# A change to a kernel

A Trainium2 kernel in Tile for eight cores. Each change is traced through the code before it is run; then its result is given, and at the end why.

## The inputs

From the reference program:

~~~python
kernel_name = 'mk_xattn_seq_d1_seqx_r4_2646a0'
~~~

The reference program's inputs, by name, type and shape, before any split over the cores:

~~~text
x: bfloat16 [2, 1024, 256]
ctx_1024: bfloat16 [2, 77, 256]
L0_xattn_sa_wq: bfloat16 [256, 256]
L0_xattn_sa_bq: bfloat16 [256]
L0_xattn_sa_wk: bfloat16 [256, 256]
L0_xattn_sa_bk: bfloat16 [256]
L0_xattn_sa_wv: bfloat16 [256, 256]
L0_xattn_sa_bv: bfloat16 [256]
L0_xattn_sa_wo: bfloat16 [256, 256]
L0_xattn_sa_bo: bfloat16 [256]
L0_xattn_ca_wq: bfloat16 [256, 256]
L0_xattn_ca_bq: bfloat16 [256]
L0_xattn_ca_wk: bfloat16 [256, 256]
L0_xattn_ca_bk: bfloat16 [256]
L0_xattn_ca_wv: bfloat16 [256, 256]
L0_xattn_ca_bv: bfloat16 [256]
L0_xattn_ca_wo: bfloat16 [256, 256]
L0_xattn_ca_bo: bfloat16 [256]
L0_xattn_ln1_g: bfloat16 [256]
L0_xattn_ln1_b: bfloat16 [256]
L0_xattn_ln2_g: bfloat16 [256]
L0_xattn_ln2_b: bfloat16 [256]
L0_xattn_ln3_g: bfloat16 [256]
L0_xattn_ln3_b: bfloat16 [256]
L0_xattn_router_w: bfloat16 [256, 8]
L0_xattn_router_b: bfloat16 [8]
L0_xattn_e_w1: bfloat16 [8, 256, 1024]
L0_xattn_e_b1: bfloat16 [8, 1024]
L0_xattn_e_w2: bfloat16 [8, 1024, 256]
L0_xattn_e_b2: bfloat16 [8, 256]
~~~

## The kernel

This version passes the check below. Lines that stand in the diff are not repeated here, as marked.

~~~python
import numpy as np
import ml_dtypes
import concourse.bass as bass
import concourse.tile as tile
from concourse import mybir
BF = mybir.dt.bfloat16
F32 = mybir.dt.float32
U32 = mybir.dt.uint32
AF = mybir.ActivationFunctionType
ALU = mybir.AluOpType
D, H, HD, FF, E = 256, 16, 16, 1024, 8
SK = 77
CAP = 64
NEG = -1.0e30
def input_shard_spec():
    return {
        "x": ("core_a", None, None),
        "ctx_1024": ("core_a", None, None),
    }
def _tables():
    p = np.arange(128)
    cols = {}
    cols["i32"] = (p[:, None] == np.arange(32)[None, :]).astype(np.float32)
    cols["tri"] = (p[:, None] < p[None, :]).astype(np.float32) + 128.0 * np.eye(128)
    cols["iota"] = np.tile(128 + np.arange(CAP)[None, :], (128, 1))
    ind = np.zeros((128, 8, CAP))
    for f in range(8):
        ind[f, f, :] = 1.0
    cols["ind"] = ind.reshape(128, 8 * CAP)
    cols["mask8"] = np.where(p[:, None] // 16 == np.arange(8)[None, :], 0.25, 0.0)
    off, parts, o = {}, [], 0
    for k, v in cols.items():
        off[k] = (o, o + v.shape[1])
        o += v.shape[1]
        parts.append(v)
    tab = np.concatenate(parts, axis=1).astype(ml_dtypes.bfloat16)
    k = np.arange(128)
    msk = np.stack(
        [
            np.where((p[:, None] < 32) & (k[None, :] > 4 * p[:, None] + r), NEG, 0.0)
            for r in range(4)
        ]
    ).astype(ml_dtypes.bfloat16)
    return tab, off, msk, np.eye(128).astype(ml_dtypes.bfloat16)
def kernel(tc, ins, outs):
    nc = tc.nc
    I = {k.replace("L0_xattn_", ""): v[tuple(slice(None) for _ in v.shape)] for k, v in ins.items()}
    out = outs[0][:, :, :]
    tab_np, off, msk_np, id_np = _tables()
# ... lines 50 to 67 stand in the diff
        r_pe = nc.tensor.partition_id() % 4
# ... lines 69 to 82 stand in the diff
            i = CN.index(name)
            with nc.allow_non_contiguous_dma(reason="small bias columns"):
                eng.dma_start(out=cols[:, 2 * i : 2 * i + 2], in_=I[name].rearrange("(k p) -> p k", p=128))
# ... lines 86 to 157 stand in the diff
        wu = pbig()
        for i in range(6):
            nc.tensor.matmul(wu[:, i % 2, :], zer[:, 0:128], zer[:], start=True, stop=True)
        xT = S([128, 2, 1024], name="xT")
# ... lines 162 to 232 stand in the diff
            on = S([128, H, HD], name="on" + nm)
# ... lines 234 to 259 stand in the diff
            z = S([128, D], name="z" + nm)
# ... lines 261 to 272 stand in the diff
            xn = S([128, D], name="xn" + nm)
            nc.gpsimd.tensor_tensor(xn[:], xg[:], b, ALU.add)
            return xn
        def cross(t, zT):
            nm = f"c{t}"
            q2 = S([128, 2, 128], name="q2" + nm)
            ps = psm([128, 2, 128])
            for m in range(2):
                for k in range(2):
# ... lines 282 to 287 stand in the diff
                for a in range(8):
                    nc.tensor.matmul(Sp[0:SK, a // 4, (a % 4) * 128 : (a % 4 + 1) * 128], K2[:, m, a, :], q2[:, m, :], start=True, stop=True)
# ... lines 290 to 300 stand in the diff
            for k in range(2):
                nc.tensor.matmul(ps[:], zT[:, k, :], F["rw"][:, k, :], start=(k == 0), stop=(k == 1))
            lg = S([128, E], F32, name="lg" + nm)
            nc.vector.tensor_tensor(lg[:], ps[:], F["rb"][:], ALU.add)
            mx = S([128, E], F32, name="mx" + nm)
# ... lines 306 to 311 stand in the diff
            for h in range(2):
# ... lines 313 to 318 stand in the diff
                cs = slice(256 * h, 256 * h + 256)
                for k in range(2):
# ... lines 321 to 330 stand in the diff
            nc.vector.tensor_scalar(den[:], th[:], -1.0, 1.0, ALU.mult, ALU.add)
            rd = S([128, E], F32, name="rd" + nm)
# ... lines 333 to 390 stand in the diff
                cc.remote_dma_broadcast_einops(ev[:], yo[:], remote_sem=recv, repeat="R p f -> S p R f")
# ... lines 392 to 464 stand in the diff
~~~

## The check

Each version is built for the chip and then run in the instruction-level simulator with its race detector on. The run must end, and the outputs must be finite and agree with the reference within bounds. A version can fail by a data race, a semaphore race, a deadlock, NaN or inf, wrong values, a read of memory that it has not written, or a refusal by the build. The simulator fills memory that was never written with NaN and refuses most reads of bytes that still belong to an earlier tile. Tile gives a tile its slot at its first write; tiles of one tag take their slots in the order in which the code first writes them, while other ready work may be reordered; a deadlock over slots is found when the kernel is built.

## Change 1, to the kernel above

~~~diff
--- before.py
+++ after.py
@@ -50,18 +50,21 @@
     tab_d = nc.inline_tensor(tab_np, name="ctab")
     msk_d = nc.inline_tensor(msk_np, name="cmask")
     id_d = nc.inline_tensor(id_np, name="cident")
+    ET = mybir.EngineType
     psS_cm = tc.psum_pool(name="psS", bufs=2)
     with (
         tc.sbuf_pool(name="sb", bufs=1) as sb,
         tc.psum_pool(name="psC", bufs=1) as psC,
+        tc.manual_schedule(engines={ET.PE, ET.Activation, ET.DVE, ET.Pool, ET.SP}),
     ):
         psS = psS_cm.__enter__()
-        def S(shape, dt=BF, name=None):
-            return sb.tile(shape, dt, name=name, tag=name)
+        st, F, W, R = {}, {}, {}, {}
+        def S(shape, dt=BF, name=None, bufs=None):
+            return sb.tile(shape, dt, name=name, tag=name, bufs=bufs)
         def pbig(dt=F32, shape=(128, 2, 512)):
             return psS.tile(list(shape), dt, name="big", tag="big")
-        def pcb():
-            return psC.tile([128, 2, 512], F32, name="cb", tag="cb")
+        def pcb(dt=F32, shape=(128, 2, 512)):
+            return psC.tile(list(shape), dt, name="cb", tag="cb")
         def psm(shape, dt=F32):
             return psC.tile(shape, dt, name="sm", tag="sm")
         r_act = nc.scalar.partition_id() % 4
@@ -69,14 +72,14 @@
         x = I["x"][0]
         x_sb = S([128, 8, D], name="x_sb")
         xv = x.rearrange("(j p) d -> p j d", p=128)
+        identt = S([128, 128], name="ident")
+        ident = identt[:]
         nc.sync.dma_start(out=x_sb[:, 0:4, :], in_=xv[:, 0:4, :])
-        identt = S([128, 128], name="ident")
         nc.scalar.dma_start(out=identt[:], in_=id_d[:, :])
-        ident = identt[:]
         def loadw(eng, name):
             t = S([128, 2, D], name=name)
             eng.dma_start(out=t[:], in_=I[name].rearrange("(k p) n -> p k n", p=128))
-            return t
+            W[name] = t
         cols = S([128, 16], name="cols")
         CN = ["sa_bq", "sa_bk", "ca_bq", "ca_bk", "ln1_g", "ln1_b", "ln2_g", "ln2_b"]
         def loadcol(eng, name):
@@ -86,72 +89,74 @@
         def loadrow(eng, name, n=D):
             t = S([128, n], name=name + "_r")
             eng.dma_start(out=t[:], in_=I[name].unsqueeze(0).broadcast_to([128, n]))
-            return t
-        W, R = {}, {}
-        W["sa_wk"] = loadw(nc.sync, "sa_wk")
-        W["sa_wq"] = loadw(nc.scalar, "sa_wq")
+            R[name] = t
+        loadw(nc.scalar, "sa_wq")
+        loadw(nc.sync, "sa_wk")
+        loadcol(nc.gpsimd, "sa_bq")
         loadcol(nc.gpsimd, "sa_bk")
-        loadcol(nc.gpsimd, "sa_bq")
         tab = S([128, tab_np.shape[1]], name="tab")
-        nc.sync.dma_start(out=tab[:], in_=tab_d[:, :])
         def T(k):
             return tab[:, off[k][0] : off[k][1]]
+        zer = S([128, 512], name="zer")
+        nc.vector.memset(zer[:], 0.0)
+        dum = S([128, 1], F32, name="dum")
+        nc.scalar.activation(dum[:], zer[:, 0:1], AF.Exp)
+        nc.sync.dma_start(out=tab[:], in_=tab_d[:, :])
         mskt = S([128, 128], name="mskt")
         nc.scalar.dma_start(out=mskt[:], in_=msk_d[bass.ds(r_act, 1)][0])
-        W["sa_wv"] = loadw(nc.sync, "sa_wv")
-        R["sa_bv"] = loadrow(nc.gpsimd, "sa_bv")
         nc.sync.dma_start(out=x_sb[:, 4:8, :], in_=xv[:, 4:8, :])
+        loadw(nc.sync, "sa_wv")
+        loadrow(nc.gpsimd, "sa_bv")
         xq = S([128, 2, D], name="xq")
         xqv = x.rearrange("(t p r) d -> r p t d", r=4, t=2)
         nc.scalar.dma_start(out=xq[:], in_=xqv[bass.ds(r_act, 1)][0])
-        W["sa_wo"] = loadw(nc.sync, "sa_wo")
+        loadw(nc.sync, "sa_wo")
         ctx_sb = S([SK, D], name="ctx_sb")
         nc.sync.dma_start(out=ctx_sb[:], in_=I["ctx_1024"][0])
         for n in ["ca_wk", "ca_wv", "ca_wq", "ca_wo"]:
-            W[n] = loadw(nc.sync, n)
-        R["sa_bo"] = loadrow(nc.gpsimd, "sa_bo")
+            loadw(nc.sync, n)
+        V = S([128, 8, H, 17], name="V")
+        V2 = S([SK, H, 17], name="V2")
+        mhalf = S([128, 1], F32, name="mhalf")
+        nc.gpsimd.memset(mhalf[:], -0.5)
+        nc.gpsimd.memset(V[:, :, :, 16:17], 1.0)
+        nc.gpsimd.memset(V2[:, :, 16:17], 1.0)
+        loadrow(nc.gpsimd, "sa_bo")
         for n in ["ca_bk", "ca_bq", "ln1_g", "ln1_b", "ln2_g", "ln2_b"]:
             loadcol(nc.gpsimd, n)
         for n in ["ca_bv", "ln1_g", "ln1_b", "ca_bo", "ln2_g", "ln2_b", "ln3_g", "ln3_b"]:
-            R[n] = loadrow(nc.gpsimd, n)
+            loadrow(nc.gpsimd, n)
         rw = S([128, 2, E], name="rw")
         nc.sync.dma_start(out=rw[:], in_=I["router_w"].rearrange("(k p) n -> p k n", p=128))
-        R["router_b"] = loadrow(nc.sync, "router_b", E)
+        loadrow(nc.sync, "router_b", E)
+        b1s = S([64, 128], name="b1s")
+        nc.sync.dma_start(out=b1s[:], in_=I["e_b1"].rearrange("e (f p) -> (e f) p", p=128))
         w1, w2 = [], []
         for c in range(4):
             a = S([128, 2, 2, FF], name=f"w1_{c}")
             nc.sync.dma_start(out=a[:], in_=I["e_w1"][2 * c : 2 * c + 2].rearrange("e (k p) f -> p e k f", p=128))
             w1.append(a)
-        b1t = S([128, E, 128], name="b1t")
-        nc.vector.memset(b1t[:], 0.0)
-        nc.sync.dma_start(out=b1t[0:8, :, :], in_=I["e_b1"].rearrange("e (f p) -> f e p", p=128))
+        b2t = S([128, 4, D], name="b2t")
+        b2v = I["e_b2"].rearrange("(c h) d -> h c d", h=2)
+        for hh in range(2):
+            nc.sync.dma_start(out=b2t[64 * hh : 64 * hh + 64], in_=b2v[hh].unsqueeze(0).broadcast_to([64, 4, D]))
         for c in range(4):
             b = S([128, 2, 8, D], name=f"w2_{c}")
             nc.sync.dma_start(out=b[:], in_=I["e_w2"][2 * c : 2 * c + 2].rearrange("e (f p) d -> p e f d", p=128))
             w2.append(b)
-        b2t = S([128, 4, D], name="b2t")
-        b2v = I["e_b2"].rearrange("(c h) d -> h c d", h=2)
-        for hh in range(2):
-            nc.sync.dma_start(out=b2t[64 * hh : 64 * hh + 64], in_=b2v[hh].unsqueeze(0).broadcast_to([64, 4, D]))
-        zer = S([128, 512], name="zer")
-        nc.vector.memset(zer[:], 0.0)
-        mhalf = S([128, 1], F32, name="mhalf")
-        nc.gpsimd.memset(mhalf[:], -0.5)
-        V = S([128, 8, H, 17], name="V")
-        nc.gpsimd.memset(V[:, :, :, 16:17], 1.0)
-        V2 = S([SK, H, 17], name="V2")
-        nc.gpsimd.memset(V2[:, :, 16:17], 1.0)
         Pd = {}
-        for d in range(4):
+        for d in range(2):
             for m in range(2):
                 P = S([128, 8, 128], name=f"P{d}_{m}")
                 if d > 0:
-                    nc.gpsimd.memset(P[:, :, 0 : 32 * d], 0.0)
+                    nc.vector.memset(P[:, :, 0 : 32 * d], 0.0)
                 Pd[d, m] = P
+        for d in range(2, 4):
+            P = S([128, 16, 128], name=f"P{d}")
+            nc.vector.memset(P[:, :, 0 : 32 * d], 0.0)
+            Pd[d] = P
         colf = S([128, 16], F32, name="colf")
         mask8 = S([128, 8], F32, name="mask8")
-        nc.vector.tensor_copy(colf[:, 0:4], cols[:, 0:4])
-        nc.vector.tensor_copy(mask8[:], T("mask8"))
         def C(name, k):
             i = 2 * CN.index(name) + k
             return colf[:, i : i + 1]
@@ -162,71 +167,103 @@
         KT = S([128, 2, 1024], name="KT")
         QZ = S([128, 2, 2, 8, 128], name="QZ")
         Qs = S([128, 2, 2, 128], name="Qs")
-        bvb = R["sa_bv"][:].rearrange("p (h e) -> p h e", h=H)
-        def keys_half(hh):
-            ps = pbig(BF, (128, 2, 1024))
+        def x_transpose(hh, ps):
             for k in range(2):
                 for j in range(4):
                     nc.tensor.transpose(ps[:, k, j * 128 : (j + 1) * 128], x_sb[:, 4 * hh + j, k * 128 : (k + 1) * 128], ident)
+                sl = slice(hh * 512, hh * 512 + 512)
+                if k == 0 or hh == 1:
+                    nc.vector.tensor_copy(xT[:, k, sl], ps[:, k, 0:512])
+                else:
+                    nc.scalar.copy(xT[:, k, sl], ps[:, k, 0:512])
+        def key_mm(hh, m, pk):
             sl = slice(hh * 512, hh * 512 + 512)
-            nc.vector.tensor_copy(xT[:, 0, sl], ps[:, 0, 0:512])
-            nc.scalar.copy(xT[:, 1, sl], ps[:, 1, 0:512])
-            pk = pbig()
+            for k in range(2):
+                nc.tensor.matmul(pk[:, m, :], W["sa_wk"][:, k, m * 128 : (m + 1) * 128], xT[:, k, sl], start=(k == 0), stop=(k == 1))
+        def key_ev(hh, m, pk):
+            sl = slice(hh * 512, hh * 512 + 512)
+            if hh == 0:
+                nc.scalar.activation(KT[:, m, sl], pk[:, m, :], AF.Identity, bias=C("sa_bk", m))
+            else:
+                nc.vector.tensor_scalar(KT[:, m, sl], pk[:, m, :], C("sa_bk", m), None, ALU.add)
+        def query_mm(t):
+            ps = psm([128, 2, 128])
             for m in range(2):
                 for k in range(2):
-                    nc.tensor.matmul(pk[:, m, :], W["sa_wk"][:, k, m * 128 : (m + 1) * 128], xT[:, k, sl], start=(k == 0), stop=(k == 1))
-            for m in range(2):
-                nc.scalar.activation(KT[:, m, sl], pk[:, m, :], AF.Identity, bias=C("sa_bk", m))
-        def queries(t):
-            xTr = [xT[:, k, t * 512 : (t + 1) * 512].rearrange("p (q r) -> p r q", r=4)[:, bass.ds(r_pe, 1), :] for k in range(2)]
-            for m in range(2):
-                ps = psm([128, 1, 128])
-                for k in range(2):
-                    nc.tensor.matmul(ps[:], W["sa_wq"][:, k, m * 128 : (m + 1) * 128], xTr[k], start=(k == 0), stop=(k == 1))
-                nc.vector.tensor_scalar(Qs[:, m, t, :], ps[:, 0, :], C("sa_bq", m), None, ALU.add)
-                for a in range(8):
-                    nc.vector.tensor_scalar(QZ[:, m, t, a, :], Qs[:, m, t, :], mask8[:, a : a + 1], None, ALU.mult)
+                    xTr = xT[:, k, t * 512 : (t + 1) * 512].rearrange("p (q r) -> p r q", r=4)[:, bass.ds(r_pe, 1), :]
+                    nc.tensor.matmul(ps[:, m : m + 1, :], W["sa_wq"][:, k, m * 128 : (m + 1) * 128], xTr, start=(k == 0), stop=(k == 1))
+            return ps
+        def query_ev(t, m, ps):
+            nc.vector.tensor_scalar(Qs[:, m, t, :], ps[:, m, :], C("sa_bq", m), None, ALU.add)
+        def query_mask(t, m, eng):
+            for a in range(8):
+                if eng is nc.gpsimd:
+                    eng.tensor_scalar(QZ[:, m, t, a, :], Qs[:, m, t, :], mask8[:, a : a + 1], 1.0, ALU.mult, ALU.mult)
+                else:
+                    eng.tensor_scalar(QZ[:, m, t, a, :], Qs[:, m, t, :], mask8[:, a : a + 1], None, ALU.mult)
         def values(kb2):
             ps = pcb()
             for u in range(2):
                 kb = kb2 * 2 + u
                 for k in range(2):
                     nc.tensor.matmul(ps[:, u, 0:256], xT[:, k, kb * 128 : (kb + 1) * 128], W["sa_wv"][:, k, :], start=(k == 0), stop=(k == 1))
+            bvb = R["sa_bv"][:].rearrange("p (h e) -> p h e", h=H)
             for u in range(2):
                 nc.vector.tensor_tensor(V[:, kb2 * 2 + u, :, 0:16], ps[:, u, 0:256].rearrange("p (h e) -> p h e", h=H), bvb, ALU.add)
-        keys_half(0)
-        queries(0)
-        values(0)
-        values(1)
-        def attn(t, part):
-            if part == 0:
-                acc = psS.tile([128, H, 17], F32, name="acc", tag="acc", bufs=1)
-                nc.tensor.matmul(acc[:], zer[:, 0:128], zer[:, 0:272].rearrange("p (h e) -> p h e", h=H), start=True, stop=False, skip_group_check=True)
-                st["acc", t] = acc
-                kbs = range(0, 4)
-            else:
-                acc = st["acc", t]
-                kbs = range(4, 8)
+        def attn(t):
+            acc = psS.tile([128, H, 17], F32, name="acc", tag="acc", bufs=1)
+            st["acc", t] = acc
             nkb = 4 * t + 4
-            for kb in kbs:
+            groups = []
+            for kb in range(0, nkb):
                 d = kb - 4 * t
+                if d < 2:
+                    groups += [(kb, d, (0,)), (kb, d, (1,))]
+                else:
+                    groups.append((kb, d, (0, 1)))
+            if t == 1:
+                groups = [g for g in groups if g[0] < 4 and g[2] == (0,)] + [g for g in groups if g[0] < 4 and g[2] == (1,)] + groups[8:]
+            def scores(g):
+                kb, d, ms = g
                 n = 128 if d < 0 else 128 - 32 * d
-                for m in range(2):
-                    Sp = pbig()
+                Sp = pbig()
+                i32 = T("i32").unsqueeze(1)
+                if len(ms) == 1:
+                    m = ms[0]
                     for b in range(2):
                         o = Sp[:, b, 0 : 4 * n].rearrange("p (a q) -> p a q", a=4)
                         nc.tensor.matmul(o, KT[:, m, kb * 128 : (kb + 1) * 128], QZ[:, m, t, 4 * b : 4 * b + 4, 128 - n :], start=True, stop=(d < 0))
                         if d >= 0:
-                            i32 = T("i32").unsqueeze(1).broadcast_to([128, 4, 32])
-                            nc.tensor.matmul(o[:, :, 0:32], mskt[:], i32, start=False, stop=True)
+                            nc.tensor.matmul(o[:, :, 0:32], mskt[:], i32.broadcast_to([128, 4, 32]), start=False, stop=True)
+                    src = Sp[:, :, 0 : 4 * n].rearrange("p b (a q) -> p b a q", q=n)
                     P = Pd[d, m] if d >= 0 else S([128, 8, 128], name=f"Pf{kb % 2}_{m}")
-                    nc.scalar.activation(
-                        P[:, :, 128 - n :].rearrange("p (b a) q -> p b a q", b=2),
-                        Sp[:, :, 0 : 4 * n].rearrange("p b (a q) -> p b a q", q=n),
-                        AF.Exp,
-                    )
+                    dst = P[:, :, 128 - n :].rearrange("p (b a) q -> p b a q", b=2)
+                else:
+                    for m in ms:
+                        o = Sp[:, m, 0 : 8 * n].rearrange("p (a q) -> p a q", a=8)
+                        nc.tensor.matmul(o, KT[:, m, kb * 128 : (kb + 1) * 128], QZ[:, m, t, :, 128 - n :], start=True, stop=False)
+                        nc.tensor.matmul(o[:, :, 0:32], mskt[:], i32.broadcast_to([128, 8, 32]), start=False, stop=True)
+                    src = Sp[:, :, 0 : 8 * n].rearrange("p b (a q) -> p b a q", q=n)
+                    P = Pd[d]
+                    dst = P[:, :, 128 - n :].rearrange("p (b a) q -> p b a q", b=2)
+                nc.scalar.activation(dst, src, AF.Exp)
+                return P
+            def pv(g, P):
+                kb, d, ms = g
+                for i, m in enumerate(ms):
                     for a in range(8):
-                        nc.tensor.matmul(acc[:, m * 8 + a, :], P[:, a, :], V[:, kb, m * 8 + a, :], start=False, stop=(kb == nkb - 1), skip_group_check=True)
+                        nc.tensor.matmul(acc[:, m * 8 + a, :], P[:, i * 8 + a, :], V[:, kb, m * 8 + a, :], start=False, stop=(kb == nkb - 1), skip_group_check=True)
+            def cost(g):
+                n = 128 if g[1] < 0 else 128 - 32 * g[1]
+                return (8 * len(g[2]) * n + 61) / 1200.0 + 0.01
+            Ps = [scores(groups[0]), scores(groups[1])]
+            nc.tensor.matmul(acc[:], zer[:, 0:128], zer[:, 0:272].rearrange("p (h e) -> p h e", h=H), start=True, stop=False, skip_group_check=True)
+            yield cost(groups[0]) + 0.3
+            for i, g in enumerate(groups):
+                if i + 2 < len(groups):
+                    Ps.append(scores(groups[i + 2]))
+                pv(g, Ps[i])
+                yield cost(groups[min(i + 1, len(groups) - 1)])
         def norm_proj(acc, wo, res, nm):
             rs = S([128, H], F32, name="rs" + nm)
             nc.vector.reciprocal(rs[:], acc[:, :, 16])
@@ -234,26 +271,26 @@
             for k in range(2):
                 hs = slice(8 * k, 8 * k + 8)
                 nc.vector.tensor_tensor(on[:, hs, :], acc[:, hs, 0:16], rs[:, hs].unsqueeze(2).broadcast_to([128, 8, HD]), ALU.mult)
+            yield 0.9
             ps = psm([128, 2, 128], BF)
             onf = on[:].rearrange("p h e -> p (h e)")
             for k in range(2):
                 nc.tensor.transpose(ps[:, k, :], onf[:, k * 128 : (k + 1) * 128], ident)
             oT = S([128, 2, 128], name="oT" + nm)
             nc.vector.tensor_copy(oT[:], ps[:])
+            yield 0.7
             pw = psm([128, D])
             nc.tensor.matmul(pw[:], ident, res, start=True, stop=False)
             for k in range(2):
                 nc.tensor.matmul(pw[:], oT[:, k, :], wo[:, k, :], start=False, stop=(k == 1))
-            return pw
+            st["pw"] = pw
         def ln_stats(y, nm):
-            st = S([128, 6], F32, name="st" + nm)
-            nc.vector.bn_stats(st[:], y)
+            s6 = S([128, 6], F32, name="st" + nm)
+            nc.vector.bn_stats(s6[:], y)
             mv = S([128, 2], F32, name="mv" + nm)
-            nc.vector.bn_aggr(mv[:], st[:])
-            ve = S([128, 1], F32, name="ve" + nm)
-            nc.vector.tensor_scalar(ve[:], mv[:, 1:2], 1e-5, None, ALU.add)
+            nc.vector.bn_aggr(mv[:], s6[:])
             rstd = S([128, 1], F32, name="rstd" + nm)
-            nc.gpsimd.tensor_tensor(rstd[:], ve[:], mhalf[:], ALU.pow)
+            nc.gpsimd.scalar_tensor_tensor(rstd[:], mv[:, 1:2], 1e-5, mhalf[:], ALU.add, ALU.pow)
             return mv, rstd
         def ln_z(y, nm):
             mv, rstd = ln_stats(y[:], nm)
@@ -261,12 +298,13 @@
             for k in range(2):
                 ks = slice(k * 128, k * 128 + 128)
                 nc.vector.tensor_scalar(z[:, ks], y[:, ks], mv[:, 0:1], rstd[:], ALU.subtract, ALU.mult)
+            yield 2.9
             ps = psm([128, 2, 128], BF)
             for k in range(2):
                 nc.tensor.transpose(ps[:, k, :], z[:, k * 128 : (k + 1) * 128], ident)
             zT = S([128, 2, 128], name="zT" + nm)
             nc.vector.tensor_copy(zT[:], ps[:])
-            return z, zT
+            st["z"] = (z, zT)
         def affine(z, g, b, nm):
             xg = S([128, D], F32, name="xg" + nm)
             nc.gpsimd.tensor_tensor(xg[:], z[:], R[g][:], ALU.mult)
@@ -282,6 +320,7 @@
                     nc.tensor.matmul(ps[:, m, :], F["wq"][:, k, m * 128 : (m + 1) * 128], zT[:, k, :], start=(k == 0), stop=(k == 1))
             for m in range(2):
                 nc.vector.tensor_scalar(q2[:, m, :], ps[:, m, :], F["bq"][:, m : m + 1], None, ALU.add)
+            yield 1.0
             P2 = []
             for m in range(2):
                 Sp = pcb()
@@ -290,11 +329,12 @@
                 P = S([SK, 8, 128], name=f"P2{t}_{m}")
                 nc.scalar.activation(P[:].rearrange("p (b a) q -> p b (a q)", b=2), Sp[0:SK], AF.Exp)
                 P2.append(P)
+                yield 1.7
             acc = psm([128, H, 17])
             for m in range(2):
                 for a in range(8):
                     nc.tensor.matmul(acc[:, m * 8 + a, :], P2[m][:, a, :], V2[:, m * 8 + a, :], start=True, stop=True)
-            return acc
+            st["acc2"] = acc
         def route(t, z, zT, x2):
             nm = f"r{t}"
             ps = psm([128, E])
@@ -306,6 +346,7 @@
             nc.vector.max(mx[:], lg[:])
             M = S([128, E], name="M" + nm)
             nc.vector.tensor_scalar(M[:], lg[:], mx[:, 1:2], None, ALU.is_ge)
+            yield 0.9
             pp = psm([128, E])
             nc.tensor.matmul(pp[:], T("tri"), M[:], start=True, stop=True)
             Sel = S([128, E, CAP], name="Sel" + nm)
@@ -313,6 +354,8 @@
                 es = slice(4 * h, 4 * h + 4)
                 nc.vector.tensor_tensor(Sel[:, es], T("iota").unsqueeze(1).broadcast_to([128, 4, CAP]), pp[:, es].unsqueeze(2).broadcast_to([128, 4, CAP]), ALU.is_equal)
             Xg = S([128, 2, E, CAP], name="Xg" + nm)
+            st["Xg", t] = Xg
+            yield 0.7
             pb = pcb()
             for h in range(2):
                 es = slice(4 * h, 4 * h + 4)
@@ -321,10 +364,13 @@
                     nc.tensor.matmul(pb[:, k, cs], z[:, k * 128 : (k + 1) * 128], Sel[:, es].rearrange("p e s -> p (e s)"), start=True, stop=True)
                 nc.vector.tensor_scalar(Xg[:, 0, es].rearrange("p e s -> p (e s)"), pb[:, 0, cs], C("ln2_g", 0), C("ln2_b", 0), ALU.mult, ALU.add)
                 nc.scalar.activation(Xg[:, 1, es].rearrange("p e s -> p (e s)"), pb[:, 1, cs], AF.Identity, bias=C("ln2_b", 1), scale=C("ln2_g", 1))
+            st["routed", t] = True
+            yield 0.6
             dm = S([128, E], F32, name="dm" + nm)
             nc.vector.tensor_scalar(dm[:], mx[:], mx[:, 0:1], None, ALU.subtract)
             th = S([128, E], F32, name="th" + nm)
             nc.scalar.activation(th[:], dm[:], AF.Tanh, scale=0.5)
+            yield 0.4
             num = S([128, E], F32, name="num" + nm)
             nc.vector.tensor_scalar(num[:], th[:], 1.0, None, ALU.add)
             den = S([128, E], F32, name="den" + nm)
@@ -333,58 +379,102 @@
             nc.vector.reciprocal(rd[:], den[:])
             ex = S([128, E], F32, name="ex" + nm)
             nc.vector.tensor_tensor(ex[:], num[:], rd[:], ALU.mult)
+            yield 0.4
             sm = S([128, 1], F32, name="sm" + nm)
             nc.vector.reduce_sum(sm[:], ex[:], axis=mybir.AxisListType.X)
             rsm = S([128, 1], F32, name="rsm" + nm)
             nc.vector.reciprocal(rsm[:], sm[:])
+            yield 0.3
             dd = S([128, 1], F32, name="dd" + nm)
             nc.vector.tensor_scalar(dd[:], ex[:, 1:2], ex[:, 0:1], rsm[:], ALU.subtract, ALU.mult)
             tt = S([128, 1], F32, name="tt" + nm)
             nc.scalar.activation(tt[:], dd[:], AF.Tanh, scale=-0.5)
-            wts = S([128, 2], F32, name="wts" + nm)
-            nc.vector.tensor_scalar(wts[:, 0:1], tt[:], 0.5, 0.5, ALU.mult, ALU.add)
-            nc.vector.tensor_scalar(wts[:, 1:2], tt[:], -0.5, 0.5, ALU.mult, ALU.add)
+            yield 0.5
+            w2nd = S([128, 1], F32, name="wts" + nm)
+            nc.vector.tensor_scalar(w2nd[:], tt[:], -0.5, 0.5, ALU.mult, ALU.add)
             f1 = S([128, E], F32, name="f1" + nm)
             nc.vector.tensor_scalar(f1[:], lg[:], mx[:, 0:1], tt[:], ALU.is_ge, ALU.mult)
             f2 = S([128, E], F32, name="f2" + nm)
-            nc.vector.scalar_tensor_tensor(f2[:], M[:], wts[:, 1:2], f1[:], ALU.mult, ALU.add)
+            nc.vector.scalar_tensor_tensor(f2[:], M[:], w2nd[:], f1[:], ALU.mult, ALU.add)
             SW = S([128, E, CAP], name="SW" + nm)
             nc.gpsimd.tensor_tensor(SW[:], Sel[:], f2[:].unsqueeze(2).broadcast_to([128, E, CAP]), ALU.mult)
+            yield 2.2
             pt = psm([128, 4, 128], BF)
             swf = SW[:].rearrange("p e s -> p (e s)")
             for c in range(4):
                 nc.tensor.transpose(pt[:, c, :], swf[:, c * 128 : (c + 1) * 128], ident)
             SWT = S([128, 4, 128], name="SWT" + nm)
             nc.vector.tensor_copy(SWT[:], pt[:])
-            return Xg, SWT
-        def moe(t, Xg, SWT, x2):
+            st["SWT", t] = SWT
+        def chain(t):
+            yield from norm_proj(st["acc", t], W["sa_wo"], xr[:, t, :], f"a{t}")
+            yield from ln_z(st["pw"], f"l1{t}")
+            z1, z1T = st["z"]
+            xr2 = affine(z1, "ln1_g", F["lb"][:], f"l1{t}")
+            yield 0.4
+            yield from cross(t, z1T)
+            st["crossed", t] = True
+            yield 0.5
+            yield from norm_proj(st["acc2"], W["ca_wo"], xr2[:], f"b{t}")
+            yield from ln_z(st["pw"], f"l2{t}")
+            z2, z2T = st["z"]
+            x2 = affine(z2, "ln2_g", R["ln2_b"][:], f"l2{t}")
+            st["x2", t] = x2
+            yield 0.4
+            yield from route(t, z2, z2T, x2)
+        def moe(t):
             nm = f"m{t}"
-            py = psE.tile([128, D], F32, name="py", tag="py", bufs=1)
-            nc.tensor.matmul(py[:], ident, x2[:], start=True, stop=False, skip_group_check=True)
-            for c in range(4):
-                hT = S([128, 2, 8, CAP], name=f"hT_{c}")
-                for u in range(2):
-                    e = 2 * c + u
-                    ph = psE.tile([128, 8, CAP], F32, name="ph", tag="ph", bufs=3)
-                    nc.tensor.matmul(ph[:].rearrange("p f s -> p (f s)"), b1t[:, e, :], T("ind"), start=True, stop=False, skip_group_check=True)
-                    for f in range(8):
-                        for k in range(2):
-                            nc.tensor.matmul(ph[:, f, :], w1[c][:, u, k, f * 128 : (f + 1) * 128], Xg[:, k, e, :], start=False, stop=(k == 1), skip_group_check=True)
-                    nc.scalar.activation(hT[:, u], ph[:], AF.Gelu)
+            hT = {}
+            def up(e):
+                c, u = divmod(e, 2)
+                if u == 0:
+                    hT[c] = S([128, 2, 8, CAP], name=f"hT_{c}")
+                ph = psE.tile([128, 8, CAP], F32, name="ph", tag="ph", bufs=3)
+                for f in range(8):
+                    for k in range(2):
+                        nc.tensor.matmul(ph[:, f, :], w1[c][:, u, k, f * 128 : (f + 1) * 128], Xg[:, k, e, :], start=(k == 0), stop=(k == 1))
+                hb = S([128, 8, CAP], F32, name="hb", bufs=3)
+                nc.vector.tensor_tensor(hb[:], ph[:], F["b1"][:, e * 8 : e * 8 + 8].unsqueeze(2).broadcast_to([128, 8, CAP]), ALU.add)
+                nc.scalar.activation(hT[c][:, u], hb[:], AF.Gelu)
+            def down(c):
                 pe = psE.tile([128, D], F32, name="pe", tag="pe", bufs=1)
                 for f in range(8):
                     for u in range(2):
-                        nc.tensor.matmul(pe[64 * u : 64 * u + 64, :], hT[:, u, f, :], w2[c][:, u, f, :], start=(f == 0), stop=(f == 7), skip_group_check=True)
+                        nc.tensor.matmul(pe[64 * u : 64 * u + 64, :], hT[c][:, u, f, :], w2[c][:, u, f, :], start=(f == 0), stop=(f == 7), skip_group_check=True)
                 eo = S([128, D], name=f"eo_{c}")
                 nc.vector.tensor_tensor(eo[:], pe[:], b2t[:, c, :], ALU.add)
-                nc.tensor.matmul(py[:], SWT[:, c, :], eo[:], start=False, stop=(c == 3), skip_group_check=True)
+                return eo
+            def scatter(c, eo):
+                nc.tensor.matmul(st["py", t][:], st["SWT", t][:, c, :], eo[:], start=False, stop=(c == 3), skip_group_check=True)
+            Xg = st["Xg", t]
+            dt = 0.62
+            for e in range(4):
+                up(e)
+                yield dt
+            py = psE.tile([128, D], F32, name="py", tag="py", bufs=1)
+            st["py", t] = py
+            nc.tensor.matmul(py[:], ident, st["x2", t][:], start=True, stop=False, skip_group_check=True)
+            prev = None
+            for c in range(4):
+                eo = down(c)
+                yield 1.2
+                for e in (2 * c + 4, 2 * c + 5):
+                    if e < 8:
+                        up(e)
+                        yield dt
+                if prev is not None:
+                    scatter(*prev)
+                prev = (c, eo)
+            yield 0.3
+            scatter(*prev)
             mv, rstd = ln_stats(py[:], nm)
             t1 = S([128, D], F32, name="t1" + nm)
             nc.vector.scalar_tensor_tensor(t1[:], py[:], mv[:, 0:1], R["ln3_g"][:], ALU.subtract, ALU.mult)
             yo = S([128, D], name="yo" + nm)
             nc.vector.scalar_tensor_tensor(yo[:], t1[:], rstd[:], R["ln3_b"][:], ALU.mult, ALU.add)
-            return yo
-        def gather(t, yo):
+            st["yo", t] = yo
+        def gather(t):
+            yo = st["yo", t]
             ev = S([128, 8, D], name=f"every{t}")
             with tc.collective(replica_groups=[list(range(8))], shared_outs=[ev[:]], sems=1) as cc:
                 (recv,) = cc.sems
@@ -392,73 +482,123 @@
                 cc.wait_inc(recv, 16, acquire=[ev[:]])
             ov = out.rearrange("b (t p r) d -> t p b (r d)", t=2, r=4)[t]
             nc.sync.dma_start(out=ov, in_=ev[:].rearrange("p (b r) d -> p b (r d)", b=2))
-        st = {}
-        F = {}
-        attn(0, 0)
-        keys_half(1)
-        queries(1)
-        values(2)
-        values(3)
-        nc.vector.tensor_copy(colf[:, 4:16], cols[:, 4:16])
         xr = S([128, 2, D], name="xr")
-        for t in range(2):
-            nc.gpsimd.tensor_tensor(xr[:, t, :], xq[:, t, :], R["sa_bo"][:], ALU.add)
-        F["lb"] = S([128, D], F32, name="lb")
-        nc.gpsimd.tensor_tensor(F["lb"][:], R["ln1_b"][:], R["ca_bo"][:], ALU.add)
         ctxT = S([128, 2, SK], name="ctxT")
-        ps = psm([128, 2, 128], BF)
-        for k in range(2):
-            nc.tensor.transpose(ps[:, k, 0:SK], ctx_sb[:, k * 128 : (k + 1) * 128], ident[0:SK, 0:SK])
-        nc.vector.tensor_copy(ctxT[:], ps[:, :, 0:SK])
         K2s = S([128, 2, SK], name="K2s")
         K2 = S([128, 2, 8, SK], name="K2")
-        ps = psm([128, 2, SK])
+        def second_half():
+            values(0)
+            yield 0.8
+            values(1)
+            yield 0.8
+            x_transpose(1, pcb(BF, (128, 2, 1024)))
+            yield 0.9
+            pq = query_mm(1)
+            pk = pcb()
+            key_mm(1, 0, pk)
+            query_ev(1, 0, pq)
+            query_ev(1, 1, pq)
+            query_mask(1, 0, nc.vector)
+            query_mask(1, 1, nc.gpsimd)
+            yield 1.2
+            key_mm(1, 1, pk)
+            for m in range(2):
+                key_ev(1, m, pk)
+            yield 1.6
+            values(2)
+            yield 0.9
+            values(3)
+            yield 0.9
+            nc.vector.tensor_copy(colf[:, 4:16], cols[:, 4:16])
+            for t in range(2):
+                nc.gpsimd.tensor_tensor(xr[:, t, :], xq[:, t, :], R["sa_bo"][:], ALU.add)
+            F["lb"] = S([128, D], F32, name="lb")
+            ps = pcb(BF, (128, 2, 1024))
+            for k in range(2):
+                nc.tensor.transpose(ps[:, k, 0:SK], ctx_sb[:, k * 128 : (k + 1) * 128], ident[0:SK, 0:SK])
+            nc.vector.tensor_copy(ctxT[:], ps[:, :, 0:SK])
+            yield 0.8
+            ps = pcb()
+            for m in range(2):
+                for k in range(2):
+                    nc.tensor.matmul(ps[:, m, 0:SK], W["ca_wk"][:, k, m * 128 : (m + 1) * 128], ctxT[:, k, :], start=(k == 0), stop=(k == 1))
+            for m in range(2):
+                nc.vector.tensor_scalar(K2s[:, m, :], ps[:, m, 0:SK], C("ca_bk", m), None, ALU.add)
+            for m in range(2):
+                for a in range(8):
+                    nc.gpsimd.tensor_scalar(K2[:, m, a, :], K2s[:, m, :], mask8[:, a : a + 1], 1.0, ALU.mult, ALU.mult)
+            nc.gpsimd.tensor_tensor(F["lb"][:], R["ln1_b"][:], R["ca_bo"][:], ALU.add)
+            yield 0.8
+            ps = pcb()
+            for k in range(2):
+                nc.tensor.matmul(ps[0:SK, 0, 0:D], ctxT[:, k, :], W["ca_wv"][:, k, :], start=(k == 0), stop=(k == 1))
+            nc.vector.tensor_tensor(V2[:, :, 0:16], ps[0:SK, 0, 0:D].rearrange("p (h e) -> p h e", h=H), R["ca_bv"][0:SK, :].rearrange("p (h e) -> p h e", h=H), ALU.add)
+            F["wq"] = S([128, 2, D], name="wqf")
+            F["rw"] = S([128, 2, E], name="rwf")
+            F["bq"] = S([128, 2], F32, name="bqf")
+            F["rb"] = S([128, E], F32, name="rbf")
+            for k in range(2):
+                nc.vector.tensor_scalar(F["wq"][:, k, :], W["ca_wq"][:, k, :], C("ln1_g", k), None, ALU.mult)
+                nc.vector.tensor_scalar(F["rw"][:, k, :], rw[:, k, :], C("ln2_g", k), None, ALU.mult)
+            yield 0.8
+            ps = pcb()
+            cb_ = 2 * CN.index("ln1_b")
+            for m in range(2):
+                for k in range(2):
+                    nc.tensor.matmul(ps[:, 0, m : m + 1], W["ca_wq"][:, k, m * 128 : (m + 1) * 128], cols[:, cb_ + k : cb_ + k + 1], start=(k == 0), stop=(k == 1))
+            nc.vector.tensor_tensor(F["bq"][:], ps[:, 0, 0:2], colf[:, 4:6], ALU.add)
+            cb_ = 2 * CN.index("ln2_b")
+            for k in range(2):
+                nc.tensor.matmul(ps[:, 1, 0:E], cols[:, cb_ + k : cb_ + k + 1].broadcast_to([128, 128]), rw[:, k, :], start=(k == 0), stop=(k == 1))
+            nc.vector.tensor_tensor(F["rb"][:], ps[:, 1, 0:E], R["router_b"][:], ALU.add)
+            yield 0.8
+            ps = pcb(BF, (128, 2, 1024))
+            nc.tensor.transpose(ps[:, 0, 0:64], b1s[:], ident[0:64, 0:64])
+            F["b1"] = S([128, 64], F32, name="b1c")
+            nc.vector.tensor_copy(F["b1"][:], ps[:, 0, 0:64])
+        def run(streams, until=None):
+            while streams and not (until and until()):
+                s = min(streams, key=lambda v: v[0])
+                try:
+                    s[0] += next(s[1])
+                except StopIteration:
+                    streams.remove(s)
+                    st["end", id(s[1])] = s[0]
+                    st["now"] = s[0]
+            return streams
+        ps = pbig(BF, (128, 2, 1024))
+        x_transpose(0, ps)
+        pk = pbig()
+        nc.vector.tensor_copy(colf[:, 0:4], cols[:, 0:4])
+        pq = query_mm(0)
+        query_ev(0, 0, pq)
+        query_ev(0, 1, pq)
+        nc.vector.tensor_copy(mask8[:], T("mask8"))
         for m in range(2):
-            for k in range(2):
-                nc.tensor.matmul(ps[:, m, :], W["ca_wk"][:, k, m * 128 : (m + 1) * 128], ctxT[:, k, :], start=(k == 0), stop=(k == 1))
-        for m in range(2):
-            nc.vector.tensor_scalar(K2s[:, m, :], ps[:, m, :], C("ca_bk", m), None, ALU.add)
-        for m in range(2):
-            for a in range(8):
-                nc.gpsimd.tensor_scalar(K2[:, m, a, :], K2s[:, m, :], mask8[:, a : a + 1], 1.0, ALU.mult, ALU.mult)
-        ps = psm([SK, D])
-        for k in range(2):
-            nc.tensor.matmul(ps[:], ctxT[:, k, :], W["ca_wv"][:, k, :], start=(k == 0), stop=(k == 1))
-        nc.vector.tensor_tensor(V2[:, :, 0:16], ps[:].rearrange("p (h e) -> p h e", h=H), R["ca_bv"][0:SK, :].rearrange("p (h e) -> p h e", h=H), ALU.add)
-        F["wq"] = S([128, 2, D], name="wqf")
-        F["rw"] = S([128, 2, E], name="rwf")
-        F["bq"] = S([128, 2], F32, name="bqf")
-        F["rb"] = S([128, E], F32, name="rbf")
-        for k in range(2):
-            nc.vector.tensor_scalar(F["wq"][:, k, :], W["ca_wq"][:, k, :], C("ln1_g", k), None, ALU.mult)
-            nc.vector.tensor_scalar(F["rw"][:, k, :], rw[:, k, :], C("ln2_g", k), None, ALU.mult)
-        ps = psm([128, 2, 4])
-        cb_ = 2 * CN.index("ln1_b")
-        for m in range(2):
-            for k in range(2):
-                nc.tensor.matmul(ps[:, m, 0:1], W["ca_wq"][:, k, m * 128 : (m + 1) * 128], cols[:, cb_ + k : cb_ + k + 1], start=(k == 0), stop=(k == 1))
-        nc.vector.tensor_tensor(F["bq"][:], ps[:, :, 0], colf[:, 4:6], ALU.add)
-        ps = psm([128, E])
-        cb_ = 2 * CN.index("ln2_b")
-        for k in range(2):
-            nc.tensor.matmul(ps[:], cols[:, cb_ + k : cb_ + k + 1].broadcast_to([128, 128]), rw[:, k, :], start=(k == 0), stop=(k == 1))
-        nc.vector.tensor_tensor(F["rb"][:], ps[:], R["router_b"][:], ALU.add)
-        def chain(t):
-            pw = norm_proj(st["acc", t], W["sa_wo"], xr[:, t, :], f"a{t}")
-            z1, z1T = ln_z(pw, f"l1{t}")
-            xr2 = affine(z1, "ln1_g", F["lb"][:], f"l1{t}")
-            acc2 = cross(t, z1T)
-            pw = norm_proj(acc2, W["ca_wo"], xr2[:], f"b{t}")
-            z2, z2T = ln_z(pw, f"l2{t}")
-            x2 = affine(z2, "ln2_g", R["ln2_b"][:], f"l2{t}")
-            Xg, SWT = route(t, z2, z2T, x2)
-            st["moe", t] = (Xg, SWT, x2)
-        chain(0)
-        attn(1, 0)
-        attn(1, 1)
-        chain(1)
+            key_mm(0, m, pk)
+            key_ev(0, m, pk)
+            query_mask(0, m, nc.vector)
+        a0 = attn(0)
+        sh = [0.5, second_half()]
+        ss = [[0.0, a0], sh]
+        run(ss, lambda: not any(v[1] is a0 for v in ss))
+        now = st["now"]
+        a1 = attn(1)
+        c0 = [now, chain(0)]
+        ss = [v for v in ss] + [[now, a1], c0]
+        run(ss, lambda: not any(v[1] is a1 for v in ss))
+        now = st["now"]
         psS_cm.__exit__(None, None, None)
         with tc.psum_pool(name="psE", bufs=1, reuse_waits="tile") as psE:
-            for t in range(2):
-                yo = moe(t, *st["moe", t])
-                gather(t, yo)
+            c1 = [now, chain(1)]
+            ss.append(c1)
+            run(ss, lambda: ("routed", 0) in st and ("crossed", 1) in st)
+            m0 = [c1[0], moe(0)]
+            ss.append(m0)
+            run(ss, lambda: ("yo", 0) in st)
+            gather(0)
+            run(ss, lambda: ("routed", 1) in st)
+            m1 = [c1[0], moe(1)]
+            ss.append(m1)
+            run(ss)
+            gather(1)
~~~

### Trace

1. Hunks in order.
- Pools: `tc.manual_schedule` over five engines is added. `S` gains `bufs`, `pcb` gains dtype and shape.
- Loads: reordered, the `load*` helpers store into `W` and `R`, `b1s` replaces `b1t`, memsets of `V`, `V2`, `mhalf`, `zer` move, and `Pd[2]`, `Pd[3]` become 16-wide tiles.
- Projections: `keys_half` and `queries` split into `x_transpose`, `key_mm`, `key_ev`, `query_mm`, `query_ev`, `query_mask`. `values` keeps tag `cb`.
- `attn`: becomes a generator with scores two groups ahead of `pv`.
- `norm_proj`, `ln_z`, `cross`, `route`: become generators that pass results through `st`. `rstd` comes from a Pool `scalar_tensor_tensor`.
- `moe`: split into `up`, `down`, `scatter`, with bias through `hb`.
- Driver: `second_half()` and `run()` interleave the streams by virtual time, and `psS` closes before `chain(1)` starts.

2. PSUM space. `psS` holds `big`, 2 slots of 2 banks, and `acc`, 1 bank: 5 banks. `psC` holds `cb`, 2 banks, and `sm`, 1 bank: 3 banks. The sum is 8. Later `psE` holds `ph` 3, `py` 1, `pe` 1: 5 banks in place of `psS`. The space fits the eight banks that the Trainium skill gives.

3. Does any `matmul` leave its bank? For d=2, `Sp[:, m, 0 : 8 * n]` has n=64, so 512 fp32, one full bank. For d=3 it has 256. The mask matmul covers 8×32 = 256 columns inside the same bank with `start=False`, after a start on all of them. The widths agree.

4. Does the two-ahead pipeline in `attn` lock up? For t=1 the first groups are kb0 to kb3 with m=0, using tags `Pf0_0`, `Pf1_0`, `Pf0_0`, `Pf1_0`. At i=0, `scores(groups[2])` writes a new `Pf0_0` before `pv(groups[0])` has been issued. On PE the order is scores g2, then pv g0. The pv needs the exp of g0, already ahead on the Activation queue. The exp of g2 waits for that pv. There is no cycle between these two queues, since `Sp` of g2 needs only the exp of g0.

5. The driver picks `min(streams, key=lambda v: v[0])`, runs that stream's next piece, and adds the yielded value. So emission order follows these numbers exactly, and code order defines which read sees which write. The costs: n=128 single gives (1024+61)/1200+0.01 = 0.914; n=96 gives 0.701; d=2 pair gives 0.914; d=3 pair gives 0.4875.

6. First run. `a0` has six groups: kb0 twice, kb1 twice, kb2, kb3. Its times are 0, 1.214, 2.128, 2.829, 3.530, 4.444, 4.932, and its end at 5.419. `sh` starts at 0.5: `values(0)` at 0.5, `values(1)` at 1.3, `x_transpose(1)` at 2.1, the query piece at 3.0, the key piece at 4.2, next due 5.8. The first `pv`, kb0 at 1.214, comes after `values(0)`. The kb2 `pv` at 4.444 comes after `values(1)`. So `V` is written in time, and `a0` ends with `sh` at 5.8 and `st["now"]` at 5.419.

7. Second run. The list is `sh` at 5.8, `a1` at 5.419, `c0` at 5.419. Does every read of `a1` and `c0` follow its writer? `a1` runs first, reading `QZ` t=1, masked at 3.0, and `KT` of the first half. That holds. Then `c0` at 5.419 runs `norm_proj`'s reciprocal and `on` from `st["acc", 0]`, and `yield 0.9` puts it at 6.319.

8. Continuing: `sh` at 5.8 runs `values(2)`, next 6.7. `c0` at 6.319 runs the transposes and `oT`, and `yield 0.7` puts it at 7.019. `a1` at 6.633 runs, next 7.547. `sh` at 6.7 runs `values(3)`, and `yield 0.9` puts it at 7.6. Now the minimum is `c0` at 7.019.

9. That piece of `c0` issues `nc.tensor.matmul(pw[:], ident, res, start=True, stop=False)`, where `res` is `xr[:, t, :]` from `chain`, t=0. Who writes `xr`? `xr = S([128, 2, D], name="xr")` only makes the handle. The only writer printed is `nc.gpsimd.tensor_tensor(xr[:, t, :], xq[:, t, :], R["sa_bo"][:], ALU.add)`, inside `second_half` after the yield of `values(3)`, hence at 7.6. The earlier write before `chain(0)` is removed by the diff. So the matmul is emitted 0.58 virtual units before the write.

10. Can the numbers tip the other way? `sh` reaches 7.6 by 0.5+0.8+0.8+0.9+1.2+1.6+0.9+0.9 = 7.6. `c0` reaches 7.019 by 5.419+0.9+0.7. Both sums are constants in the printed code, and no `yield` of `norm_proj` or `second_half` lies in omitted lines. The order is the same on every build. Dependencies come from trace order, so the matmul has no producer to wait for. The Pool write becomes a write after the read. The tile has no slot by a first write when PE reads it.

11. Remaining places. `sh` finishes at 10.8: `K2` at 8.4, `V2` and `F["wq"]` at 9.2, `F["bq"]` at 10.0. `c0` reads `F["lb"]` at 9.919, written at 8.4; `F["wq"]` and `F["bq"]` at 10.319, written by then. Those are in order, with `xr` the only miss.

12. Tag `sm` has one slot, and `acc2` stays live over `yield 0.5`. `c0` holds it from 14.719 to 15.219, before `c1` starts at 18.152. `c1` is 12.733 behind, so it holds it from 27.452 to 27.952, after `c0`'s last piece at 26.119. The slot is not contested. `st["acc2"]` is not overwritten either.

13. `chain(1)` reads `st["acc", 1]` after `psS_cm.__exit__`. The first `ph` write comes only after `("crossed", 1)`, so in code order the read precedes the reuse. Whether the builder admits a read after the pool closes is not shown.

14. Weighing. The read of `xr` by the residual matmul of `chain(0)` before any write is certain on every schedule and comes first, ahead of the closed-pool question. The bytes are unwritten, so the simulator would meet a read of never-written memory. NaN downstream would be only its consequence. The forecast is a failure by a read of unwritten memory.

Verdict before the run: it reads memory that it has not written, or goes out of bounds (chance of passing: 5 in 100).

### Result

The version was refused by the build.

~~~text
ValueError: I-487: Engine Pool is invalid for TensorScalarPtr instruction. Must be DVE. A scalar_tensor_tensor runs only on the Vector engine (DVE), and the compiler refuses the program. Use nc.vector.scalar_tensor_tensor
~~~

## Trying a fix

The message names a `scalar_tensor_tensor` issued on Pool, an instruction that only DVE runs. The one printed call on Pool is in `ln_stats`: the change fused the DVE add of 1e-5 and the Pool `ALU.pow` into `nc.gpsimd.scalar_tensor_tensor(rstd[:], mv[:, 1:2], 1e-5, mhalf[:], ALU.add, ALU.pow)`. The repair must supply both operations legally. The earlier pair, add on DVE and pow by a Pool `tensor_tensor`, passed before, so it is safer than an untried pow on DVE. All other printed `scalar_tensor_tensor` calls use `nc.vector`. The refusal also hides the fault of step 9: `chain(0)` reads `xr` at 7.019, but its write is emitted at 7.6. Placing that write before the yield after `values(3)` emits it at 6.7.

~~~diff
--- before.py
+++ after.py
@@ -291,5 +291,7 @@
             nc.vector.bn_aggr(mv[:], s6[:])
             rstd = S([128, 1], F32, name="rstd" + nm)
-            nc.gpsimd.scalar_tensor_tensor(rstd[:], mv[:, 1:2], 1e-5, mhalf[:], ALU.add, ALU.pow)
+            ve = S([128, 1], F32, name="ve" + nm)
+            nc.vector.tensor_scalar(ve[:], mv[:, 1:2], 1e-5, None, ALU.add)
+            nc.gpsimd.tensor_tensor(rstd[:], ve[:], mhalf[:], ALU.pow)
             return mv, rstd
         def ln_z(y, nm):
@@ -509,8 +511,8 @@
             yield 0.9
             values(3)
+            for t in range(2):
+                nc.gpsimd.tensor_tensor(xr[:, t, :], xq[:, t, :], R["sa_bo"][:], ALU.add)
             yield 0.9
             nc.vector.tensor_copy(colf[:, 4:16], cols[:, 4:16])
-            for t in range(2):
-                nc.gpsimd.tensor_tensor(xr[:, t, :], xq[:, t, :], R["sa_bo"][:], ALU.add)
             F["lb"] = S([128, D], F32, name="lb")
             ps = pcb(BF, (128, 2, 1024))
~~~

No `scalar_tensor_tensor` remains on Pool, and `xr` is written at 6.7, before its read at 7.019. The new `ve` tiles take one fp32 column each and use instructions that the first version already built. The `xr` write needs only `xq` and `sa_bo`, both loaded earlier. What remains is the unproved rest of the change: the read of `acc` after `psS` closes, and slot waits under the manual order. A pass is more likely than not. Chance of passing: 72 in 100.

The patched version passed the check.

The run confirms that the patched version builds and passes the simulator, though it was not run on a chip. The patch cures the build fault and gives up only the fused add and pow: one DVE instruction returns to each `ln_stats` call. The move of the `xr` write adds no wait beyond the one its reader needs. It was not tested alone, so step 9's read before write rests on the recount.

## Why change 1 failed

The rule that decides is one of engine: a `scalar_tensor_tensor` belongs to DVE. It comes from the build's message. Before the change these lines were protected by their split, an add on DVE and a `tensor_tensor` with `ALU.pow` on Pool. Shapes and order play no part in the refusal.

For `xr` the rule is that a read must come after its write in the order in which the code issues them, since Tile takes dependencies from that order. A generator's yields set that order here. The old kernel wrote `xr` in straight code before `chain(0)`.

On a chip. The build refuses this version, so no program exists and nothing reaches a chip.

The trace in hindsight. No step tested the faulty line. Step 1 recorded "`rstd` comes from a Pool `scalar_tensor_tensor`", and no later step asked whether Pool has that instruction. The diff gave the hint: two calls on two engines were fused onto Pool, while every other printed `scalar_tensor_tensor` uses `nc.vector`.

Steps 5 to 9 recount correctly and point to a second fault, likely but shown by no run of its own. The patched version removes it by issuing the write at 6.7.

Step 14 is false in ranking that read first and in its forecast of a read of unwritten memory. A version is built before it is simulated, so an instruction that the build refuses stops it before any simulated read.

To carry over. When a change fuses two operations into one and puts it on Pool, check that the fused instruction exists on that engine before tracing any order of events.
